# A change to a kernel

A Trainium2 kernel in raw Bass. Each change is traced through the code before it is run; then its result is given, and at the end why.

## The inputs

From the reference program:

~~~python
kernel_name = 'mk_flamingo_gated_d2_seqx_r4_fb84e5'
~~~

The reference program's inputs, by name, type and shape:

~~~text
x: float32 [16, 100, 512]
ctx_512: float32 [16, 361, 128]
g_xattn: float32 [2]
g_ffn: float32 [2]
L0_xattn_Wq: float32 [2048, 512]
L0_xattn_w_kc_q: float32 [16, 128, 384]
L0_xattn_w_kc_kv: float32 [16, 128, 128]
L0_xattn_W_qr: float32 [16, 384, 64]
L0_xattn_W_kr: float32 [16, 128, 64]
L0_xattn_Wo: float32 [512, 2048]
L0_ffn_w_gate: float32 [2048, 512]
L0_ffn_w_up: float32 [2048, 512]
L0_ffn_w_down: float32 [512, 2048]
L1_xattn_Wq: float32 [512, 512]
L1_xattn_Wkv_expand: float32 [1024, 128]
L1_xattn_Wout: float32 [512, 512]
L1_ffn_Wr: float32 [512, 7]
L1_ffn_br: float32 [7]
L1_ffn_gate_bias: float32 [7]
L1_ffn_Wup: float32 [7, 512, 512]
L1_ffn_bup: float32 [7, 512]
L1_ffn_Wgate: float32 [7, 512, 512]
L1_ffn_bgate: float32 [7, 512]
L1_ffn_Wdown: float32 [7, 512, 512]
L1_ffn_bdown: float32 [7, 512]
L1_ffn_Wsu: float32 [512, 512]
L1_ffn_bsu: float32 [512]
L1_ffn_Wsg: float32 [512, 512]
L1_ffn_bsg: float32 [512]
L1_ffn_Wsd: float32 [512, 512]
L1_ffn_bsd: float32 [512]
~~~

## The kernel

This version passes the check below. Parts that the changes do not touch are left out, as marked.

~~~python
from contextlib import ExitStack
import concourse.bass as bass
from concourse import mybir
from concourse.alu_op_type import AluOpType as ALU
F32 = mybir.dt.float32
F32R = mybir.dt.float32r
BF16 = mybir.dt.bfloat16
I32 = mybir.dt.int32
ACT = mybir.ActivationFunctionType
AX = mybir.AxisListType
B, S, D = 16, 100, 512
L, DC = 361, 128
# ... lines 13 to 21 left out
NT = 400
GB = NT // S
# ... lines 24 to 29 left out
class Core:
    def __init__(self, nc, ctx):
# ... lines 32 to 52 left out
        self.ps = ctx.enter_context(nc.psum_tensor("banks", [128, 8, 512], F32))
# ... lines 54 to 90 left out
def norm_rstd_dve(dve, core, std, rstd, tiles, earlier=0, all_rows=False):
    lo, hi = tiles.start, tiles.stop
    dve.wait_ge(std, earlier + 1)
    rows = slice(0, 128 if all_rows else S)
# ... lines 95 to 112 left out
def latent_attention(core, x_in, ctx_in, g_x, g_f, w_pack, rope_q, rope_k, w_ffn, w_quant, x_mid):
    nc, ps = core.nc, core.ps
    tag = "la_"
    RUNS = 2 * PAIRS
    with ExitStack() as own:
# ... lines 118 to 130 left out
        qh, ql = sb("q_high", [DK, 2, NT], F32R), sb("q_low", [DK, 2, NT], F32R)
        roped = sb("q_roped", [128, 2, 2, CB, NT])
        rank = sb("q_rank", [2 * R, NT])
# ... lines 134 to 162 left out
        m_psum, m_high, m_low = sem("wout_psum"), sem("wout_high"), sem("wout_low")
# ... lines 164 to 169 left out
        t_psum, t_out = sem("probs_t_psum"), sem("probs_t_out")
        v_psum, v_high, v_low = sem("ctx_psum"), sem("ctx_high"), sem("ctx_low")
        o_psum, o_add = sem("out_psum"), sem("out_added")
# ... lines 173 to 175 left out
        UNITS = 2 * (HT // NT)
# ... lines 177 to 186 left out
        T_BANK, V_BANK, O_BANK = 2, 4, 6
        C_BANKS = (5, O_BANK)
        B_BANKS = (3, 7)
        K_BANKS = ((T_BANK, O_BANK), B_BANKS)
        KV_BANKS = (T_BANK, V_BANK)
# ... lines 192 to 214 left out
        with nc.Block() as block:
            @block.sync
            def _(sp):
# ... lines 218 to 247 left out
                for n in range(2, RUNS + 1):
                    refill_sums(n - 1)
                    refill_signs(n - 2, slice(3, None))
                    if n == RUNS:
                        refill_signs(n - 1, slice(0, None))
                        continue
                    if n == PAIRS + 2:
                        sp.wait_ge(o_add, PAIRS * HB)
# ... lines 256 to 266 left out
                    refill_signs(n - 1, slice(0, 3))
                sp.wait_ge(q_out, 16 * len(chunks))
                for k in range(1, len(core.batches)):
                    sp.wait_ge(o_add, (RUNS - 1) * HB + core.batches[k].stop - HB)
# ... lines 271 to 274 left out
            def _(pool):
# ... lines 276 to 294 left out
                def rotate(half, batches):
                    src = raw_all[0:LC] if half else kv
                    half_d = DC // 2
                    pool.wait_ge(kv_loaded, 16 * (half + 1))
                    if half:
                        pool.wait_ge(tab_k, 32)
                    for b in batches:
                        i = half * HB + b
# ... lines 303 to 310 left out
                        if half:
# ... lines 312 to 344 left out
            def _(pe):
# ... lines 346 to 355 left out
                def turn_kv(n, b):
# ... lines 357 to 360 left out
                    elif n and b == 0:
                        pe.wait_ge(t_out, n * ITEMS)
# ... lines 363 to 369 left out
                def project(n, u, blocks=range(KC)):
# ... lines 371 to 375 left out
                    for k in blocks:
                        xs = slice(run * NT, (run + 1) * NT)
                        wc = slice(h * 128, (h + 1) * 128)
                        for j, (a, b) in enumerate(((wqh, xth), (wqh, xtl), (wql, xth))):
                            mm = pe.matmul(ps[:, u % 2, 0:NT], a[:, k, wc], b[:, k, xs],
# ... lines 381 to 383 left out
                def widen(n, u, c):
# ... lines 385 to 391 left out
                    wc = slice(h * CQ + c * 128, h * CQ + (c + 1) * 128)
                    for j, (a, b) in enumerate(((wch, qh), (wch, ql), (wcl, qh))):
                        mm = pe.matmul(ps[:, B_BANKS[k % 2], 0:NT], a[:, wc], b[:, u % 2, :],
                                       start=(j == 0), stop=(j == 2))
                    mm.then_inc(b_psum, 1)
                def narrow(n, run, part, parts):
# ... lines 398 to 404 left out
                    for j in range(part * each, (part + 1) * each):
                        v, c = STEPS[j]
                        for h in range(2):
                            mm = pe.matmul(ps[h * R:(h + 1) * R, C_BANKS[run], 0:NT], w["r"][:, j, h, :],
# ... lines 409 to 414 left out
                def absorb(n, run):
                    w = wview(n)
                    pe.wait_ge(c_done, n * (UNITS // 2) + run + 1)
                    for h in range(2):
                        pe.matmul(ps[:, K_BANKS[run][h], 0:NT], w["kr"][h * R:(h + 1) * R, :],
# ... lines 420 to 424 left out
                def scores(n, j):
# ... lines 426 to 429 left out
                    qs = slice(b * S, (b + 1) * S)
# ... lines 431 to 434 left out
                def turn_probs(n, j):
                    pe.wait_ge(s_norm, n * ITEMS + j + 1)
                    if j >= 1:
                        pe.wait_ge(t_out, n * ITEMS + j)
                    for c in range(LCN):
                        mm = pe.transpose(ps[0:LC, T_BANK, c * S:(c + 1) * S],
                                          prob[:, j % 4, c * LC:(c + 1) * LC], core.ident[0:S, 0:S])
                    mm.then_inc(t_psum, 1)
                def mix(n, b):
                    pe.wait_ge(t_out, n * ITEMS + 2 * b + 2)
                    if b >= 1:
                        pe.wait_ge(v_low, n * HB + b)
                    else:
                        pe.wait_ge(m_low, n * 2 + 1)
# ... lines 449 to 453 left out
                def out(n, b):
                    pe.wait_ge(v_low, n * HB + b + 1)
                    if b == 0:
                        pe.wait_ge(m_low, n * 2 + 2)
                    else:
                        pe.wait_ge(o_add, n * HB + b)
                    for h in range(2):
                        for j, (a, c) in enumerate(((ch, mh), (ch, ml), (cl, mh))):
                            mm = pe.matmul(ps[0:S, O_BANK, :], a[:, b % 2, h, :], c[:, h, :],
# ... lines 463 to 536 left out
            def _(act):
# ... lines 538 to 542 left out
                def x_split(t):
                    act.wait_ge(x_t, t + 1)
                    act.copy(xth[:, :, t % HB * S:(t % HB + 1) * S], bank_rows(B_BANKS[t % 2])).then_inc(x_high, 1)
                def kv_split(n, b):
                    act.wait_ge(kv_t, n // PAIRS * HB + b + 1)
                    act.copy(kvh[:, b, 0:L], ps[:, KV_BANKS[b % 2], 0:L]).then_inc(kv_high, 1)
                def high(n, u):
# ... lines 550 to 552 left out
                    act.copy(qh[:, u % 2, :], ps[:, u % 2, 0:NT]).then_inc(a_high, 1)
                def rank_out(n, run):
                    act.wait_ge(c_psum, n * (UNITS // 2) + run + 1)
                    act.copy(rank[:], ps[:, C_BANKS[run], 0:NT]).then_inc(c_done, 1)
                def qk_high(n, run):
                    for h in range(2):
                        act.wait_ge(k_psum, n * UNITS + 2 * run + h + 1)
                        act.copy(kh[:, h, run * NT:(run + 1) * NT],
                                 ps[:, K_BANKS[run][h], 0:NT]).then_inc(k_high, 1)
# ... lines 562 to 565 left out
                def std(half):
                    ts = slice(half * HB, (half + 1) * HB)
                    act.wait_ge(x_var, (half + 1) * HB)
# ... lines 569 to 584 left out
                def pair(n):
# ... lines 586 to 612 left out
                    for s in range(SLOTS):
# ... lines 614 to 622 left out
                        if s in range(MIX, MIX + ITEMS, 2):
# ... lines 624 to 627 left out
                            act.copy(ch[:, b % 2, :, :].rearrange("p h s -> p (h s)"),
                                     ps[:, V_BANK, 0:2 * S]).then_inc(v_high, 1)
                        if 2 <= s < ITEMS + 2:
# ... lines 631 to 635 left out
                            act.copy(probt[:, b % 2, :, j % 2, :],
                                     ps[0:LC, T_BANK, 0:LCN * S].rearrange("p (c s) -> p c s", c=LCN)
                                     ).then_inc(t_out, 1)
# ... lines 639 to 657 left out
                for w, high_part, _low in parts0:
                    act.copy(high_part, w).then_inc(w_high, 1)
# ... lines 660 to 675 left out
            def _(dve):
                def stats(t):
                    dve.bn_stats(core.stats[:, t, :], core.x[:, t, :]).then_inc(x_bn, 1)
                def variances(half):
                    for t in range(half * HB, (half + 1) * HB):
                        dve.wait_ge(x_bn, t + 1)
                        dve.bn_aggr(core.mv[:, t, :], core.stats[:, t, :]).then_inc(x_var, 1)
                def x_split(t):
                    dve.wait_ge(x_high, t + 1)
                    xs = slice(t % HB * S, (t % HB + 1) * S)
# ... lines 686 to 691 left out
                def low(n, u):
                    dve.wait_ge(a_high, n * UNITS + u + 1)
                    dve.tensor_tensor(ql[:, u % 2, :], ps[:, u % 2, 0:NT], qh[:, u % 2, :].bitcast(F32),
                                      ALU.subtract).then_inc(a_low, 1)
                def rope(n, u, c):
# ... lines 697 to 705 left out
                    for v in range(2):
                        dve.tensor_tensor(
                            roped[:, h, v, c, :].rearrange("p (b s) -> p b s", b=GB),
                            ps[:, B_BANKS[k % 2], 0:NT].rearrange("p (b s) -> p b s", b=GB),
# ... lines 710 to 715 left out
                def qk_low(n, run, h):
                    dve.wait_ge(k_high, n * UNITS + 2 * run + h + 1)
                    rs = slice(run * NT, (run + 1) * NT)
                    dve.tensor_tensor(kl[:, h, rs], ps[:, K_BANKS[run][h], 0:NT],
                                      kh[:, h, rs].bitcast(F32), ALU.subtract).then_inc(k_low, 1)
                def wout_low(n, h):
                    dve.wait_ge(m_high, n * 2 + h + 1)
                    dve.scalar_tensor_tensor(out=ml[:, h, :], in0=ps[:, 4 + h, :],
                                             scalar=core.gates[:, 0:1], in1=mh[:, h, :].bitcast(F32),
                                             op0=ALU.mult, op1=ALU.subtract).then_inc(m_low, 1)
# ... lines 726 to 746 left out
                def pair(n):
# ... lines 748 to 787 left out
                    for s in range(SLOTS):
# ... lines 789 to 812 left out
                        if s in range(OUT, OUT + ITEMS, 2):
# ... lines 814 to 816 left out
                            dve.tensor_tensor(x, x, ps[0:S, O_BANK, :], ALU.add).then_inc(o_add, 1)
# ... lines 818 to 852 left out
def quantised_ffn(core, w_quant, x_mid, x_next, shared, w_att, ctx_in):
    nc, ps = core.nc, core.ps
    tag = "qf_"
    GATE, UP, DOWN = range(3)
    with ExitStack() as own:
# ... lines 858 to 863 left out
        identb = sb("identity_bf16", [128, 128], BF16)
# ... lines 865 to 886 left out
        t_psum, t_out = sem("h_t_psum"), sem("h_t_out")
        o_psum, o_add = sem("out_psum"), sem("out_added")
# ... lines 889 to 893 left out
        def pst(half, n):
            return ps[:, 4 + half, :].bitcast(BF16)[:, 0:IC // 2 * n].rearrange("p (k s) -> p k s", k=IC // 2)
        def cols(t):
            return slice(t * 128, t * 128 + rows_of_tile(t))
        with nc.Block() as block:
            @block.sync
            def _(sp):
# ... lines 901 to 906 left out
                for t in range(PT):
                    sp.wait_ge(o_add, t + 1)
# ... lines 909 to 913 left out
            def _(pool):
                pool.memset(rnd[:], ROUND).then_inc(consts, 1)
                pool.tensor_copy(identb[:], core.ident[:]).then_inc(consts, 1)
# ... lines 917 to 933 left out
            def _(pe):
                def turn_x(t):
                    n = rows_of_tile(t)
                    pe.wait_ge(n_q, t + 1)
                    if t >= FIRST:
                        if t >= FIRST + 1:
                            pe.wait_ge(o_add, t - FIRST)
# ... lines 941 to 943 left out
                    for k in range(KC):
                        mm = pe.transpose(psx(t)[:, k, :], xq[0:n, t % 2, k * 128:(k + 1) * 128], identb[0:n, 0:n])
# ... lines 946 to 961 left out
                def turn(t):
                    n = rows_of_tile(t)
                    pe.wait_ge(h_q, t + 1)
                    for half in range(2):
                        if t:
                            pe.wait_ge(t_out, t * 2 + half - 1)
                        for k in range(IC // 2):
                            i = half * (IC // 2) + k
                            mm = pe.transpose(pst(half, n)[:, k, :], hq[0:n, t % 2, i * 128:(i + 1) * 128],
                                              identb[0:n, 0:n])
                        mm.then_inc(t_psum, 1)
                def narrow(t):
# ... lines 974 to 976 left out
                    if t >= 2:
                        pe.wait_ge(o_add, t - 1)
                    pe.wait_ge(x_done, min(PT, t + FIRST))
                    pe.wait_ge(t_out, t * 2 + 2)
# ... lines 981 to 999 left out
            def _(act):
# ... lines 1001 to 1005 left out
                def x_turned(t):
                    act.wait_ge(x_t, t + 1)
                    act.copy(xqt[:, :, cols(t)], psx(t)).then_inc(x_done, 1)
# ... lines 1009 to 1015 left out
                def turn(t):
                    n = rows_of_tile(t)
                    for half in range(2):
                        act.wait_ge(t_psum, t * 2 + half + 1)
                        if t >= 2:
                            act.wait_ge(o_psum, t - 1)
                        act.copy(hqt[:, t % 2, half * (IC // 2):(half + 1) * (IC // 2), 0:n], pst(half, n)).then_inc(t_out, 1)
# ... lines 1023 to 1051 left out
            def _(dve):
                def x_scales(t):
                    n = rows_of_tile(t)
                    k = slice(t, t + 1)
# ... lines 1056 to 1074 left out
                def widen(t, c):
                    n, par = rows_of_tile(t), t % 2
                    cs = slice(c * 512, (c + 1) * 512)
# ... lines 1078 to 1085 left out
                def h_scales(t):
                    n, par = rows_of_tile(t), t % 2
                    k = slice(par, par + 1)
# ... lines 1089 to 1104 left out
                def add(t):
# ... lines 1106 to 1108 left out
                    dve.scalar_tensor_tensor(out=x, in0=ps[0:n, 6 + t % 2, :], scalar=oscale[0:n, t % 2:t % 2 + 1],
                                             in1=x, op0=ALU.mult, op1=ALU.add).then_inc(o_add, 1)
                def batch_stats(g, half):
                    dve.wait_ge(core.rows_in[g], 16 * GB)
                    for b in range(2):
                        b += g * GB + 2 * half
# ... lines 1115 to 1139 left out
                        if c == 0 and FIRST <= t + FIRST - 1 < PT:
                            if t:
                                x_quantise(t + FIRST - 1)
                        if c == 1:
                            for g, steps in enumerate(((7, 8), (11, 12))):
                                if t - 1 in steps:
                                    batch_stats(g, steps.index(t - 1))
                    h_scales(t)
                    if t + FIRST < PT:
                        x_scales(t + FIRST)
                    if t:
                        add(t - 1)
                    h_quantise(t)
                batch_stats(1, 1)
                add(PT - 1)
    return wa
H1 = 16
HD = D // H1
HPB = 128 // HD
A_Q, A_O, A_K, A_V = 0, KC * D, 2 * KC * D, 2 * KC * D + D
A_ALL = A_V + D
FAR = -3.0e38
GROUPS = B // GB
VR = 6
PR = 5
class AttentionWeights:
    def __init__(self, core, ctx):
        self.all = core.sbuf("ca_weights", [128, A_ALL], F32, ctx, "right")[:]
        self.qh, self.ql, self.oh, self.ol = (core.sbuf("ca_" + n, [128, KC, D], F32R, ctx, "right")[:] for n in (
            "wq_high", "wq_low", "wo_high", "wo_low"))
        self.lat = core.sbuf("ca_latents", [128, B, DC], F32, ctx, "right")[:]
        self.loaded, self.lat_loaded = core.sem("ca_weights_in"), core.sem("ca_latents_in")
        self.high = core.sem("ca_weights_high")
    def load(self, sp, w_att, ctx_in):
        sp.dma_start(self.all, w_att).then_inc(self.loaded, 16)
        sp.dma_start(self.lat, ctx_in).then_inc(self.lat_loaded, 16)
    def split(self, pool, zero):
        pool.wait_ge(self.loaded, 16)
        for i, (high, low, at) in enumerate(((self.qh, self.ql, A_Q), (self.oh, self.ol, A_O))):
            hv, lv = (a.rearrange("p k d -> p (k d)") for a in (high, low))
            raw = self.all[:, at:at + KC * D]
            pool.tensor_tensor(hv, raw, zero[:, 0:1].to_broadcast([128, KC * D]), ALU.add).then_inc(self.high, 1)
            pool.wait_ge(self.high, i + 1)
            pool.tensor_tensor(lv, raw, hv.bitcast(F32), ALU.subtract)
        pool.wait_ge(self.lat_loaded, 16)
def causal_attention(core, wa, x_next):
    nc, ps = core.nc, core.ps
    tag = "ca_"
    with ExitStack() as own:
        def sb(name, shape, dt=F32):
            return core.sbuf(tag + name, shape, dt, own)
        def sem(name):
            return core.sem(tag + name)
        w, lat = wa.all, wa.lat[0:S]
        xn = sb("xn", [S, 2, D])
        xth, xtl = sb("xn_t_high", [128, KC, NT], F32R), sb("xn_t_low", [128, KC, NT], F32R)
        latt = sb("latents_t", [DC, B, S])
        qt = sb("q_t", [128, 2, KC, NT])
        kt = sb("k_t_by_head", [128, 2, KC, GB, 2, S])
        v = sb("values", [S, VR, D])
        p = sb("probs", [S, PR, HPB * S])
        pt = sb("probs_t", [S, 2, KC, HPB * S])
        oh, ol = sb("heads_high", [128, 2, KC, S], F32R), sb("heads_low", [128, 2, KC, S], F32R)
        mask = sb("mask", [S, S])
        maskb, identb = sb("mask_bf16", [S, 2, S], BF16), sb("identity_bf16", [S, S], BF16)
        even = sb("head_is_even", [128, 2])
        mx, sm, rs = sb("maxima", [S, 4, HPB]), sb("sums", [S, 4, HPB]), sb("rsums", [S, 4, HPB])
        mask_zero, consts, parity = sem("mask_zero"), sem("consts"), sem("parity")
        var, std, rstd = sem("mean_var"), sem("std"), sem("rstd")
        normed, x_t, x_high, x_low = sem("normed"), sem("x_transposed"), sem("x_high"), sem("x_low")
        l_t, l_out = sem("latents_transposed"), sem("latents_t_out")
        q_psum, q_out, k_psum, k_out = sem("q_psum"), sem("q_out"), sem("k_psum"), sem("k_out")
        v_psum, v_out = sem("v_psum"), sem("v_out")
        s_psum, s_max, s_sub, s_exp = sem("scores"), sem("scores_max"), sem("scores_less_max"), sem("scores_exp")
        s_sum, s_rec, s_norm = sem("exp_sum"), sem("rsum"), sem("probs_normed")
        t_psum, t_out = sem("probs_t_psum"), sem("probs_t_out")
        m_psum, m_high, m_low = sem("heads_psum"), sem("heads_high"), sem("heads_low")
        o_psum, o_add, n_bn, late_bn = sem("out_psum"), sem("out_added"), sem("new_bn"), sem("late_bn")
        LATE, LATE_AT = B - GB, 4
        ITEMS = B * KC
# ... lines 1220 to 1231 stand in the diff
            if kind == "k":
                return k_out, 2 * (g * KC + i + 1)
            if kind == "q":
                return q_out, g * KC + i + 1
            return v_out, g * GB + i + 1
        def front_at(s):
            return (s // NF + 1, s % NF) if s < NF * (GROUPS - 1) else None
        with nc.Block() as block:
            @block.sync
            def _(sp):
                for b in (LATE + 1, LATE + 2, LATE, LATE + 3):
                    core.load_rows(sp, x_next, b)
            @block.gpsimd
            def _(pool):
                pool.memset(mask[:], 0.0).then_inc(mask_zero, 1)
                pool.wait_ge(mask_zero, 1)
                pool.affine_select(out=mask[:], in_=mask[:], compare_op=ALU.is_ge, fill=FAR, base=0,
                                   pattern=[[-1, S]], channel_multiplier=1).then_inc(mask_zero, 1)
                pool.memset(even[:], 0.0).then_inc(parity, 1)
                pool.wait_ge(parity, 1)
                for h in range(HPB):
                    pool.memset(even[h * HD:(h + 1) * HD, h % 2:h % 2 + 1], 1.0).then_inc(consts, 1)
                    pool.wait_ge(consts, 1 + h)
                pool.wait_ge(mask_zero, 2)
                pool.tensor_copy(identb[:], core.ident[0:S, 0:S]).then_inc(consts, 1)
                for h in range(2):
                    pool.tensor_copy(maskb[:, h, :], mask[:]).then_inc(consts, 1)
                pool.wait_ge(rstd, 6)
                def norm(t):
                    if t >= 2:
                        pool.wait_ge(x_t, t - 1)
                    if t >= LATE:
                        pool.wait_ge(rstd, 12)
                    pool.tensor_scalar(xn[:, t % 2, :], core.x[:, t, :], core.rstd[:, t:t + 1],
                                       core.nmr[:, t:t + 1], ALU.mult, ALU.add).then_inc(normed, 1)
                def normalise(j):
                    pool.wait_ge(s_rec, j + 1)
                    k = p[:, j % PR, :].rearrange("p (h s) -> p h s", h=HPB)
                    pool.tensor_tensor(k, k, rs[:, j % 4, :].unsqueeze(2).to_broadcast([S, HPB, S]),
                                       ALU.mult).then_inc(s_norm, 1)
                for t in range(GB + 2):
                    norm(t)
                for s in range(SLOTS):
                    piece = front_at(s)
                    if piece and FRONT[piece[1]][0] == "x":
                        t = piece[0] * GB + FRONT[piece[1]][1] + 2
                        if t < min(B, (piece[0] + 1) * GB + 2):
                            norm(t)
                    if 1 <= s <= ITEMS:
                        normalise(s - 1)
            @block.tensor
            def _(pe):
                def front(g, k, n):
                    kind, i = FRONT[k]
                    bank = front_bank(n)
                    if n >= 2:
                        kind2, i2 = FRONT[(n - 2) % NF]
                        pe.wait_ge(*reader(kind2, (n - 2) // NF, i2))
                    if kind == "x":
                        t = g * GB + i
                        pe.wait_ge(normed, t + 1)
                        for c in range(KC):
                            mm = pe.transpose(ps[:, bank, c * S:(c + 1) * S], xn[:, t % 2, c * 128:(c + 1) * 128],
                                              core.ident[0:S, 0:S])
                        mm.then_inc(x_t, 1)
                    elif kind == "k":
                        pe.wait_ge(l_out, g + 1)
                        pe.matmul(ps[:, bank, 0:NT], w[:, A_K + i * 128:A_K + (i + 1) * 128],
                                  latt[:, g * GB:(g + 1) * GB, :].rearrange("p b s -> p (b s)"),
                                  start=True, stop=True).then_inc(k_psum, 1)
                    elif kind == "q":
                        pe.wait_ge(x_low, (g + 1) * GB)
                        for c in range(KC):
                            for j, (a, x) in enumerate(((wa.qh, xth), (wa.qh, xtl), (wa.ql, xth))):
                                mm = pe.matmul(ps[:, bank, 0:NT], a[:, c, i * 128:(i + 1) * 128], x[:, c, :],
                                               start=(c == 0 and j == 0), stop=(c == KC - 1 and j == 2))
                        mm.then_inc(q_psum, 1)
                    else:
                        pe.matmul(ps[0:S, bank, :], latt[:, g * GB + i, :], w[:, A_V:A_ALL],
                                  start=True, stop=True).then_inc(v_psum, 1)
                def scores(j):
                    b, c = j // KC, j % KC
# ... lines 1314 to 1343 stand in the diff
                            at = c * 128 + h * HD
                            mm = pe.matmul(ps[hp, M_BANK, c * S:(c + 1) * S], v[:, b % VR, at:at + HD],
                                      pt[:, b % 2, c, h * S:(h + 1) * S], start=True, stop=True)
# ... lines 1347 to 1354 stand in the diff
                                           start=(c == 0 and k == 0), stop=(c == KC - 1 and k == 2))
                    mm.then_inc(o_psum, 1)
                for g in range(GROUPS):
                    for t in range(GB):
                        mm = pe.transpose(ps[:, g, t * S:(t + 1) * S], lat[:, g * GB + t, :], core.ident[0:S, 0:S])
                    mm.then_inc(l_t, 1)
                pe.wait_ge(consts, 7)
                for k in range(NF):
                    front(0, k, k)
                pe.wait_ge(l_out, GROUPS)
                for s in range(SLOTS):
                    if s < ITEMS:
                        scores(s)
                    if 0 <= s - TURN_AT < ITEMS:
                        turn(s - TURN_AT)
                    if s >= MIX_AT and (s - MIX_AT) % KC == 0 and (s - MIX_AT) // KC < B:
                        mix((s - MIX_AT) // KC)
                    piece = front_at(s)
                    if piece:
                        front(piece[0], piece[1], NF + s)
                    if s >= OUT_AT and (s - OUT_AT) % KC == 0 and (s - OUT_AT) // KC < B:
                        out((s - OUT_AT) // KC)
            @block.scalar
            def _(act):
                def front(g, k, n):
                    kind, i = FRONT[k]
                    bank = front_bank(n)
                    if kind == "x":
                        t = g * GB + i
                        act.wait_ge(x_t, t + 1)
                        if g:
                            act.wait_ge(q_psum, g * KC)
                        act.copy(xth[:, :, i * S:(i + 1) * S],
                                 ps[:, bank, 0:KC * S].rearrange("p (c s) -> p c s", c=KC)).then_inc(x_high, 1)
                    elif kind == "k":
                        act.wait_ge(k_psum, g * KC + i + 1)
                        if g >= 2:
                            act.wait_ge(s_psum, (g - 1) * GB * KC)
                        for h in range(2):
                            act.activation(kt[:, g % 2, i, :, h, :],
                                           ps[:, bank, 0:NT].rearrange("p (b s) -> p b s", b=GB), ACT.Copy,
                                           scale=even[:, h:h + 1]).then_inc(k_out, 1)
                    elif kind == "q":
                        act.wait_ge(q_psum, g * KC + i + 1)
                        if g >= 2:
                            act.wait_ge(s_psum, (g - 1) * GB * KC)
                        act.activation(qt[:, g % 2, i, :], ps[:, bank, 0:NT], ACT.Copy,
                                       scale=float(HD) ** -0.5).then_inc(q_out, 1)
                    else:
                        b = g * GB + i
                        act.wait_ge(v_psum, b + 1)
                        if b >= VR:
                            act.wait_ge(m_psum, b - VR + 1)
                        act.copy(v[:, b % VR, :], ps[0:S, bank, :]).then_inc(v_out, 1)
                def turn(j):
                    b, c = j // KC, j % KC
# ... lines 1411 to 1417 stand in the diff
                def high(b):
                    act.wait_ge(m_psum, b + 1)
                    if b >= 2:
                        act.wait_ge(o_psum, b - 1)
                    act.activation(oh[:, b % 2].rearrange("p c s -> p (c s)"), ps[:, M_BANK, 0:KC * S], ACT.Copy,
                                   scale=core.gates[:, 1:2]).then_inc(m_high, 1)
                def root(lo, hi):
                    act.wait_ge(var, hi)
                    act.activation(core.std[:, lo:hi], core.mv[:, lo:hi, 1], ACT.Sqrt,
                                   bias=core.eps[0:S, 0:1]).then_inc(std, 1)
                root(0, LATE)
                act.wait_ge(consts, 7)
                for g in range(GROUPS):
                    act.wait_ge(l_t, g + 1)
                    act.copy(latt[:, g * GB:(g + 1) * GB, :].rearrange("p b s -> p (b s)"),
                             ps[:, g, 0:NT]).then_inc(l_out, 1)
                for k in range(NF):
                    front(0, k, k)
                for s in range(SLOTS):
                    piece = front_at(s - 1) if s else None
                    if piece:
                        front(piece[0], piece[1], NF + s - 1)
                    if 0 <= s - TURN_AT < ITEMS:
                        turn(s - TURN_AT)
                    if s < ITEMS:
                        exp(s)
                    if s == LATE_AT + GB:
                        root(LATE, B)
                    if s >= MIX_AT and (s - MIX_AT) % KC == 0 and (s - MIX_AT) // KC < B:
                        high((s - MIX_AT) // KC)
            @block.vector
            def _(dve):
                def front(g, k, n):
                    kind, i = FRONT[k]
                    bank = front_bank(n)
                    if kind == "x":
                        dve.wait_ge(x_high, g * GB + i + 1)
                        dve.tensor_tensor(xtl[:, :, i * S:(i + 1) * S],
                                          ps[:, bank, 0:KC * S].rearrange("p (c s) -> p c s", c=KC),
# ... lines 1457 to 1463 stand in the diff
                    dve.wait_ge(s_max, j + 1)
                    if j >= PR:
                        dve.wait_ge(t_psum, j - PR + 1)
                    dve.tensor_tensor(p[:, j % PR, :].rearrange("p (b h s) -> p b h s", b=2, h=2), banks,
                                      mx[:, j % 4, :].rearrange("p (b h) -> p b h", b=2).unsqueeze(3)
                                      .to_broadcast([S, 2, 2, S]), ALU.subtract).then_inc(s_sub, 1)
                def sums(j):
                    dve.wait_ge(s_exp, j + 1)
                    if j >= 4:
                        dve.wait_ge(s_norm, j - 3)
                    dve.tensor_reduce(sm[:, j % 4, :], p[:, j % PR, :].rearrange("p (h s) -> p h s", h=HPB), AX.X,
                                      ALU.add).then_inc(s_sum, 1)
                    dve.wait_ge(s_sum, j + 1)
                    dve.reciprocal(rs[:, j % 4, :], sm[:, j % 4, :]).then_inc(s_rec, 1)
                def low(b):
                    dve.wait_ge(m_high, b + 1)
                    dve.scalar_tensor_tensor(out=ol[:, b % 2].rearrange("p c s -> p (c s)"),
                                             in0=ps[:, M_BANK, 0:KC * S], scalar=core.gates[:, 1:2],
                                             in1=oh[:, b % 2].rearrange("p c s -> p (c s)").bitcast(F32),
                                             op0=ALU.mult, op1=ALU.subtract).then_inc(m_low, 1)
                def add(b):
                    dve.wait_ge(o_psum, b + 1)
                    dve.tensor_tensor(core.x[:, b, :], core.x[:, b, :], ps[0:S, O_BANK, :], ALU.add).then_inc(o_add, 1)
                def stats(t):
                    dve.bn_stats(core.stats[:, t, :], core.x[:, t, :]).then_inc(late_bn, 1)
                def spread(t):
                    dve.bn_aggr(core.mv[:, t, :], core.stats[:, t, :]).then_inc(var, 1)
                dve.wait_ge(core.rows_in[2], 16 * GB)
                for t in range(LATE - GB, LATE):
                    stats(t)
                dve.wait_ge(late_bn, GB)
                for t in range(LATE):
                    spread(t)
                norm_rstd_dve(dve, core, std, rstd, range(LATE))
                for k in range(NF):
                    front(0, k, k)
                for s in range(SLOTS):
                    if s < ITEMS:
                        less_max(s)
                    if s == LATE_AT:
                        dve.wait_ge(core.rows_in[3], 16 * GB)
                    if LATE_AT <= s < LATE_AT + GB:
                        stats(LATE + s - LATE_AT)
                    if s == LATE_AT + GB:
                        dve.wait_ge(late_bn, 2 * GB)
                        for t in range(LATE, B):
                            spread(t)
                    if s == LATE_AT + GB + 1:
                        norm_rstd_dve(dve, core, std, rstd, range(LATE, B), 1)
                    if 1 <= s <= ITEMS:
                        sums(s - 1)
                    piece = front_at(s - 1) if s else None
                    if piece:
                        front(piece[0], piece[1], NF + s - 1)
                    if s >= MIX_AT and (s - MIX_AT) % KC == 0 and (s - MIX_AT) // KC < B:
                        low((s - MIX_AT) // KC)
                    if s >= OUT_AT and (s - OUT_AT) % KC == 0 and (s - OUT_AT) // KC < B:
                        add((s - OUT_AT) // KC)
                    if s >= STATS_AT and (s - STATS_AT) % KC == 0:
                        b = (s - STATS_AT) // KC
                        dve.wait_ge(o_add, b + 1)
                        dve.bn_stats(core.stats[:, b, :], core.x[:, b, :]).then_inc(n_bn, 1)
E = 7
EA = E + 1
MATS = 3
UP, GATE, DOWN = range(MATS)
BT = 128
BN = 2 * BT
N_TOK = B * S
ROWS = N_TOK + BT
SH_TILES = -(-N_TOK // BT)
SH = -(-SH_TILES // 2)
RB = E + (2 * N_TOK - E) // BN
RT = 2 * RB
BLOCKS = SH + RB
YS = 8
PGW = 64 + EA
XR = 6
def tiles_of(j):
    return SH_TILES - 2 * (SH - 1) if j == SH - 1 else 2
# ... lines 1544 to 1549 left out
def expert_ffn(core, w_exp, b_exp, b_down, w_router, b_router, order, tokens, out):
    nc, ps = core.nc, core.ps
# ... lines 1552 to 1554 left out
    with ExitStack() as own:
# ... lines 1556 to 1570 left out
        XT = 2 * KC * NT
        xt = yflat[:, 0:XT].rearrange("p (g k n) -> p g k n", g=2, k=KC)
        lt = [a.rearrange("p (g n) -> p g n", g=2) for a in (yflat[0:EA, XT:XT + 2 * NT], gflat[0:EA, 0:2 * NT])]
# ... lines 1574 to 1583 left out
        both, earlier = sb("chosen", [S, B, E]), sb("earlier_in_tile", [S, B, E])
        top = sb("top", [S, B])
        before, ones = sb("before", [S, S]), sb("ones", [S, 128])
# ... lines 1587 to 1649 left out
        with nc.Block() as block:
# ... lines 1651 to 1706 left out
            def _(act):
                def high(v, m):
# ... lines 1709 to 1716 left out
                    act.copy(wh[:, m, :], raw[:, m, :]).then_inc(w_high[m], 1)
# ... lines 1718 to 1723 left out
                def turned(t):
# ... lines 1725 to 1728 left out
                    act.copy(xt[:, g % 2, :, t % GB * S:(t % GB + 1) * S],
                             ps[:, t % 4, 0:KC * S].rearrange("p (k s) -> p k s", k=KC)).then_inc(x_out[0], 1)
                def logits(g):
                    act.wait_ge(x_routed, g + 1)
                    act.copy(lt[g // 2][:, g % 2, :], ps[0:EA, 4 + g % 2, 0:NT]).then_inc(lt_out, 1)
                def block_high(j):
                    act.wait_ge(t_psum, j + 1)
                    act.copy(xbh[:, j % 2, :, 0:width(j)], turnb(width(j))).then_inc(xb_high, 1)
# ... lines 1737 to 1744 left out
                def gate(j):
                    n = width(j)
                    for c in range(KC + 1):
# ... lines 1748 to 1752 left out
                        if c >= 1:
                            act.wait_ge(g_mul, j * KC + c)
                            act.copy(gh[:, c - 1, 0:n], gm[:, c - 1, 0:n]).then_inc(g_high, 1)
                def turn_probs(half):
                    for k in range(2):
                        act.wait_ge(pg_t, 2 * half + k + 1)
                        act.copy(pgt[:, 8 * half + 4 * k:8 * half + 4 * k + 4, :].rearrange("p t s -> p (t s)"),
# ... lines 1760 to 2068 left out
            def _(pe):
# ... lines 2070 to 2133 left out
                def turn_probs(half):
                    if half == 0:
# ... lines 2136 to 2139 left out
                    for t in range(8 * half, 8 * half + 8):
# ... lines 2141 to 2160 left out
                def route(g):
# ... lines 2162 to 2165 left out
                    for k in range(KC):
                        mm = pe.matmul(ps[0:EA, 4 + g % 2, 0:NT], wr[:, k, :], xt[:, g % 2, k, :],
# ... lines 2168 to 2211 left out
        core = Core(nc, ctx)
# ... lines 2213 to 2226 left out
    return (np.repeat(np.sin(f), 2, axis=-1).astype(np.float32),
            np.repeat(np.cos(f), 2, axis=-1).astype(np.float32))
def layouts(np, inputs):
# ... lines 2230 to 2240 left out
    arrays["ctx_rows"] = np.stack([rows128(half) for half in c], 0)
# ... lines 2242 to 2296 left out
~~~

## The check

Each version is built for the chip and then run in the instruction-level simulator with its race detector on. The run must end, and the outputs must be finite and agree with the reference within bounds. A version can fail by a data race, a semaphore race, a deadlock, NaN or inf, wrong values, a read of memory that it has not written, or a refusal by the build. The simulator fills memory that was never written with NaN and refuses most reads of bytes that still belong to an earlier tile. The race detector takes semaphore waits and drains, with what follows from them, as order. Queue order serves between TensorE's matmuls and transposes, except in the row-tile case below; on another engine it does not order a compute instruction's write after an earlier compute instruction's read, whatever the distance. It also counts as data races, when nothing orders them, two engines on one PSUM bank and 32-partition quadrant, reads included; two matmuls from different row tiles of one tiling mode into one bank and quadrant; and two Pool instructions in which different Q7 cores both read or both write the same 16 partitions, the cores being counted from each operand's start partition. A wait on an engine's compute instruction covers its earlier compute instructions. Most reads of SBUF or PSUM bytes last written under another tensor's name are refused, padding included.

## Change 1, to the kernel above

~~~diff
--- before.py
+++ after.py
@@ -1220,12 +1220,15 @@
         TURN_AT, MIX_AT, OUT_AT = 3, 7, 9
         STATS_AT = OUT_AT + 2
         SLOTS = ITEMS + STATS_AT - KC + 1
-        T_BANK, M_BANK, O_BANK = 2, 4, 5
+        T_BANK, M_BANK = 4, 5
+        O_BANK = M_BANK
         FRONT = [("x", 0), ("x", 1), ("x", 2), ("x", 3), ("k", 0), ("k", 1), ("q", 0), ("k", 2),
                  ("q", 1), ("k", 3), ("q", 2), ("v", 0), ("q", 3), ("v", 1), ("v", 2), ("v", 3)]
         NF = len(FRONT)
         def front_bank(k):
             return 6 + k % 2
+        def score_banks(j):
+            return slice(j % 2 * 2, j % 2 * 2 + 2)
         def reader(kind, g, i):
             if kind == "x":
                 return x_low, g * GB + i + 1
@@ -1314,30 +1317,30 @@
                     g = b // GB
                     pe.wait_ge(q_out, g * KC + c + 1)
                     pe.wait_ge(k_out, 2 * (g * KC + c + 1))
-                    if j >= 1:
-                        pe.wait_ge(s_sub, j)
+                    if j >= 2:
+                        pe.wait_ge(s_sub, j - 1)
                     for r in range(2):
                         half = slice(r * 64, (r + 1) * 64)
-                        pe.matmul(ps[0:S, r, 0:2 * S], qt[half, g % 2, c, b % GB * S:(b % GB + 1) * S],
+                        pe.matmul(ps[0:S, score_banks(j), 0:2 * S][:, r, :], qt[half, g % 2, c, b % GB * S:(b % GB + 1) * S],
                                   kt[half, g % 2, c, b % GB, :, :].rearrange("p h s -> p (h s)"),
                                   start=True, stop=False)
                     for r in range(2):
-                        mm = pe.matmul(ps[0:S, r, 0:2 * S], identb[:], maskb[:].rearrange("p h s -> p (h s)"),
+                        mm = pe.matmul(ps[0:S, score_banks(j), 0:2 * S][:, r, :], identb[:], maskb[:].rearrange("p h s -> p (h s)"),
                                        start=False, stop=True)
                     mm.then_inc(s_psum, 1)
                 def turn(j):
                     pe.wait_ge(s_norm, j + 1)
-                    if j >= 2:
-                        pe.wait_ge(t_out, j - 1)
+                    if j >= 1:
+                        pe.wait_ge(t_out, j)
                     for h in range(HPB):
-                        mm = pe.transpose(ps[0:S, T_BANK + j % 2, h * S:(h + 1) * S], p[:, j % PR, h * S:(h + 1) * S],
+                        mm = pe.transpose(ps[0:S, T_BANK, h * S:(h + 1) * S], p[:, j % PR, h * S:(h + 1) * S],
                                           core.ident[0:S, 0:S])
                     mm.then_inc(t_psum, 1)
                 def mix(b):
                     pe.wait_ge(t_out, (b + 1) * KC)
                     pe.wait_ge(v_out, b + 1)
                     if b >= 1:
-                        pe.wait_ge(m_low, b)
+                        pe.wait_ge(o_add, b)
                     for c in range(KC):
                         for h in range(HPB):
                             hp = slice(h * HD, (h + 1) * HD)
@@ -1347,8 +1350,6 @@
                     mm.then_inc(m_psum, 1)
                 def out(b):
                     pe.wait_ge(m_low, b + 1)
-                    if b >= 1:
-                        pe.wait_ge(o_add, b)
                     for c in range(KC):
                         for k, (a, m) in enumerate(((oh, wa.oh), (oh, wa.ol), (ol, wa.oh))):
                             mm = pe.matmul(ps[0:S, O_BANK, :], a[:, b % 2, c, :], m[:, c, :],
@@ -1411,7 +1412,7 @@
                     act.wait_ge(t_psum, j + 1)
                     if b >= 2:
                         act.wait_ge(m_psum, b - 1)
-                    act.copy(pt[:, b % 2, c, :], ps[0:S, T_BANK + j % 2, 0:NT]).then_inc(t_out, 1)
+                    act.copy(pt[:, b % 2, c, :], ps[0:S, T_BANK, 0:NT]).then_inc(t_out, 1)
                 def exp(j):
                     act.wait_ge(s_sub, j + 1)
                     act.activation(p[:, j % PR, :], p[:, j % PR, :], ACT.Exp).then_inc(s_exp, 1)
@@ -1457,7 +1458,7 @@
                                           xth[:, :, i * S:(i + 1) * S].bitcast(F32), ALU.subtract).then_inc(x_low, 1)
                 def less_max(j):
                     four = "p b (h s) -> p b h s"
-                    banks = ps[0:S, 0:2, 0:2 * S].rearrange(four, h=2)
+                    banks = ps[0:S, score_banks(j), 0:2 * S].rearrange(four, h=2)
                     dve.wait_ge(s_psum, j + 1)
                     dve.tensor_reduce(mx[:, j % 4, :].rearrange("p (b h) -> p b h", b=2), banks, AX.X,
                                       ALU.max).then_inc(s_max, 1)
~~~

### Trace

1. The hunks in order.
- Constants: `T_BANK, M_BANK = 4, 5` and `O_BANK = M_BANK`. The transposed probabilities take bank 4, and heads and output share bank 5. New `score_banks(j)` gives banks 0-1 for even j and 2-3 for odd j.
- `scores`: the wait goes from `s_sub >= j` to `s_sub >= j - 1`, and the output goes to `ps[0:S, score_banks(j), 0:2 * S][:, r, :]`.
- `turn` on TensorE: one bank instead of two, and the wait becomes `t_out >= j`.
- `mix`: `m_low >= b` becomes `o_add >= b`.
- `out`: the `o_add` wait is gone.
- ScalarE `turn`: reads `T_BANK`.
- `less_max`: reads `score_banks(j)`.

2. Operand shapes. `score_banks(0)` is slice(0, 2), `score_banks(1)` is slice(2, 4) and `score_banks(2)` is slice(0, 2) again. Indexing the view with `[:, r, :]` gives [100, 200] at bank 2(j%2)+r. That is 800 bytes, inside one 2 KiB bank. Indexing an access pattern a second time also occurs in `psx(t)[:, k, :]`. The VectorE view is [100, 2, 2, 100] as before, only its base moves. Each instruction has one PSUM tensor input. All of this is legal.

3. First use of banks 2 and 3. Before the slots, latents are transposed into `ps[:, g, t * S:(t + 1) * S]` for g = 0..3, and ScalarE reads each bank before `l_out`. Could scores(1) overwrite bank 2 or 3 under that read? TensorE executes `pe.wait_ge(l_out, GROUPS)` before slot 0, so all four copies have finished. The front pieces use banks 6 and 7 only. No overlap there.

4. Reuse of score banks.
- j=0 and j=1 have no `s_sub` wait, and write banks 0-1 and 2-3.
- j=2 waits for `s_sub >= 1`: the subtraction of item 0 is complete, and it followed the maximum of item 0 through `s_max >= 1`. Both readers of banks 0-1 are done.
- j=33 waits for 32, so item 31, the last user of banks 2-3, is read out. j=63 waits for 62, covering item 61.

While VectorE reads item j, TensorE can at most write item j+1, in the other pair. No bank is shared by the two engines.

5. Accumulation and row tiles in scores. For r=0 the operand rows are 0:64, for r=1 they are 64:128, and the outputs go to different banks. A given bank always receives the same r: banks 0 and 2 take r=0, banks 1 and 3 take r=1. So two 64-row tiles never meet in one bank. The mask matmul (100 rows, `start=False`) follows in each bank. The PSUM page of the Trainium skill says that a first matmul clears the bits of its own bank only, so the start in bank 2(j%2)+1 leaves the neighbouring sum alone. Columns 0:200 of all four written quadrants have their bits set by the start matmul. The mask adds correctly.

6. What did the stronger `s_sub` wait carry for others? `less_max(j)` overwrites `mx[:, j % 4]`, last read by the subtraction of j-4. VectorE queue order does not serve as write-after-read order. Now `s_psum >= j+1` follows `s_sub >= j-1`, which means item j-2 is subtracted. For j=4, item 2 is covered and so is item 0. The slack shrinks from j-1 to j-2, still past j-4.

`p[:, j % PR, :]` is guarded by `t_psum >= j - PR + 1`: at j=5 it needs 1, so turn(0) is complete. That turn waited for `s_norm >= 1`, behind the exp and the sum of item 0. `sm` and `rs` are guarded by `s_norm >= j - 3`. ScalarE's rewrites of `qt` and `kt` for g>=2 wait for `s_psum` counts, which still mean completed score matmuls. Nothing else hangs on the removed count.

7. Bank 4. TensorE turn(0) waits only for `s_norm >= 1`. No other instruction in this block names bank 4 now; the heads moved to bank 5. turn(1) waits for `t_out >= 1`, the ScalarE copy of item 0. turn(30) waits for 30 and turn(63) waits for 63. ScalarE copies item j after `t_psum >= j+1`. Writer and reader strictly alternate.

8. Does the tighter `t_out` wait form a cycle? TensorE slot s does turn(s-3), needing ScalarE turn(s-4), which stands in ScalarE slot s-1 before exp(s-1). That needs `t_psum >= s-3`, from TensorE slot s-1, and at most front piece s-2. ScalarE must also have passed exp(s-2), which needs `less_max(s-2)`; VectorE there waits for `t_psum >= s-6` and scores(s-2), all earlier TensorE work. Slot 3: turn(0), no `t_out` wait. Slot 4: turn(1) needs turn(0) copied in ScalarE slot 3. Dependencies point to earlier work, so progress holds.

9. Bank 5, walked in order.
- b=0: mix(0) at slot 7 writes 128 partitions by 400 columns. high(0) reads after `m_psum >= 1`, low(0) after `m_high >= 1`. out(0) at slot 9 waits for `m_low >= 1`, so both reads are complete, then writes 0:100 by 512. add(0) reads after `o_psum >= 1`.
- b=1: mix(1) at slot 11 waits for `o_add >= 1`, so add(0) has read the output. high(1) waits for `m_psum >= 2`, hence cannot meet add(0) in the bank.
- b=15: mix at slot 67 waits for `o_add >= 15`, out at 69 waits for `m_low >= 16`, add at 69 within 72 slots.

Is the `m_low >= b` removed from mix still implied? `o_add >= b` needs `o_psum >= b`, so out(b-1) ran after `m_low >= b`. Is the `o_add >= b` removed from out implied? out(b) follows mix(b), which executed that wait on the same engine. Both hold.

10. Contents of bank 5. mix uses `start=True, stop=True` on each piece, so each overwrites and stale output bits do not matter. Its four heads write different column tiles with the same 100-row operand, so row tiles do not differ. out starts at c=0, k=0, clearing the bits of all four quadrants, then accumulates eleven more matmuls with no mix between them. The values are as before. `oh` and `ol` slots are still guarded by `o_psum >= b - 1` in `high`.

11. Can mix(b) waiting for `o_add` deadlock? TensorE slot 7+4b needs add(b-1) at VectorE slot 5+4b. VectorE needs scores(5+4b), the exp of item 4+4b, normalisation counts and front piece 4+4b, all issued before TensorE slot 7+4b. high(b-1) and low(b-1) sit in slot 3+4b. For b=1, VectorE slot 9 includes `norm_rstd_dve(..., 1)`, fed by ScalarE's `root(LATE, B)` in slot 8, whose `var` comes from VectorE slot 8; ScalarE gets there through exp(8), needing only scores(8). Pool reaches its `rstd >= 12` wait at slot 18 only. There is no cycle.

12. Semaphore ownership. `s_sub` and `o_add` are raised by VectorE alone and `t_out` by ScalarE alone, each in sequence. The changed waits have thresholds met by one determined increment.

13. Weighing. No fault came out of the printed lines; the interior of `norm_rstd_dve` is left out but unchanged. The riskiest new access is mix(b) writing bank 5, shared with the output sum; `pe.wait_ge(o_add, b)` closes it one way and `pe.wait_ge(m_low, b + 1)` in `out` the other. The forecast is a pass.

Verdict before the run: it passes the check (chance of passing: 95 in 100).

### Result

The version passed the check. It also gave the right result on a Trainium2 chip.

## Why change 1 passed

A near version failed with a data race:

~~~text
PsumBankConflict: PSUM bank conflict (core 0): DVE READ(banks) and the earlier PE WRITE(banks) both use PSUM bank 0, partitions 0-31, and nothing orders them: the earlier instruction is PE instruction #5480 and engine DVE is only synchronized with PE instructions through #5473.
Prior Instruction I-15577 :  PE Matmult out=[dt.float32@banks_set+256:[[4096, 100], [1, 200]]] in=[dt.bfloat16@ca_mask_bf16_set:[[200, 100], [1, 200]], dt.bfloat16@ca_identity_bf16_set:[[100, 100], [1, 100]]] start_tensor_calc=False stop_tensor_calc=True tile_size=(128, 128) tile_position=(0, 0) 
[cut]
~~~

From that version to this one (the hunks that bear on the fault; one other is left out):

~~~diff
--- before.py
+++ after.py
@@ -1221,5 +1221,6 @@
         STATS_AT = OUT_AT + 2
         SLOTS = ITEMS + STATS_AT - KC + 1
-        T_BANK, M_BANK, O_BANK = 2, 4, 5
+        T_BANK, M_BANK = 4, 5
+        O_BANK = M_BANK
         FRONT = [("x", 0), ("x", 1), ("x", 2), ("x", 3), ("k", 0), ("k", 1), ("q", 0), ("k", 2),
                  ("q", 1), ("k", 3), ("q", 2), ("v", 0), ("q", 3), ("v", 1), ("v", 2), ("v", 3)]
@@ -1227,6 +1228,6 @@
         def front_bank(k):
             return 6 + k % 2
-        def score_cols(j):
-            return slice(j % 2 * 256, j % 2 * 256 + 2 * S)
+        def score_banks(j):
+            return slice(j % 2 * 2, j % 2 * 2 + 2)
         def reader(kind, g, i):
             if kind == "x":
@@ -1321,17 +1322,17 @@
                     for r in range(2):
                         half = slice(r * 64, (r + 1) * 64)
-                        pe.matmul(ps[0:S, r, score_cols(j)], qt[half, g % 2, c, b % GB * S:(b % GB + 1) * S],
+                        pe.matmul(ps[0:S, score_banks(j), 0:2 * S][:, r, :], qt[half, g % 2, c, b % GB * S:(b % GB + 1) * S],
                                   kt[half, g % 2, c, b % GB, :, :].rearrange("p h s -> p (h s)"),
                                   start=True, stop=False)
                     for r in range(2):
-                        mm = pe.matmul(ps[0:S, r, score_cols(j)], identb[:], maskb[:].rearrange("p h s -> p (h s)"),
+                        mm = pe.matmul(ps[0:S, score_banks(j), 0:2 * S][:, r, :], identb[:], maskb[:].rearrange("p h s -> p (h s)"),
                                        start=False, stop=True)
                     mm.then_inc(s_psum, 1)
                 def turn(j):
                     pe.wait_ge(s_norm, j + 1)
-                    if j >= 2:
-                        pe.wait_ge(t_out, j - 1)
+                    if j >= 1:
+                        pe.wait_ge(t_out, j)
                     for h in range(HPB):
-                        mm = pe.transpose(ps[0:S, T_BANK + j % 2, h * S:(h + 1) * S], p[:, j % PR, h * S:(h + 1) * S],
+                        mm = pe.transpose(ps[0:S, T_BANK, h * S:(h + 1) * S], p[:, j % PR, h * S:(h + 1) * S],
                                           core.ident[0:S, 0:S])
                     mm.then_inc(t_psum, 1)
@@ -1340,5 +1341,5 @@
                     pe.wait_ge(v_out, b + 1)
                     if b >= 1:
-                        pe.wait_ge(m_low, b)
+                        pe.wait_ge(o_add, b)
                     for c in range(KC):
                         for h in range(HPB):
@@ -1350,6 +1351,4 @@
                 def out(b):
                     pe.wait_ge(m_low, b + 1)
-                    if b >= 1:
-                        pe.wait_ge(o_add, b)
                     for c in range(KC):
                         for k, (a, m) in enumerate(((oh, wa.oh), (oh, wa.ol), (ol, wa.oh))):
@@ -1460,5 +1459,5 @@
                 def less_max(j):
                     four = "p b (h s) -> p b h s"
-                    banks = ps[0:S, 0:2, score_cols(j)].rearrange(four, h=2)
+                    banks = ps[0:S, score_banks(j), 0:2 * S].rearrange(four, h=2)
                     dve.wait_ge(s_psum, j + 1)
                     dve.tensor_reduce(mx[:, j % 4, :].rearrange("p (b h) -> p b h", b=2), banks, AX.X,
~~~

The risky edit is letting TensorE run one item ahead of VectorE: `scores(j)` now waits only for `pe.wait_ge(s_sub, j - 1)`, so item j may be written while `less_max(j-1)` still reads. What keeps this right is `return slice(j % 2 * 2, j % 2 * 2 + 2)`: item j-1 is in the other pair of banks, and the wait covers item j-2, the last user of this pair.

The near version has the same wait but parts the items by columns, `slice(j % 2 * 256, j % 2 * 256 + 2 * S)`, inside banks 0 and 1. Its message names a mask matmul at `banks_set+256`, the odd item's half of bank 0, against a VectorE read of bank 0 synchronized with PE only through #5473, before #5480. The read is likely that of `less_max` for the preceding even item; the message does not name it. Different columns do not help: the message states the conflict by bank and partitions, and the PSUM page of the Trainium skill says disjoint columns of one bank and quadrant still collide.

Two pairs need banks 2 and 3, so the transposes shrink to bank 4 under `pe.wait_ge(t_out, j)`, and heads and output share bank 5. There `pe.wait_ge(o_add, b)` in `mix` and `pe.wait_ge(m_low, b + 1)` in `out` order each writer after the other's readers.

The trace in hindsight. The forecast was right. Step 4 decided it: item 2 needs `s_sub >= 1` and item 33 needs 32, and TensorE can be only one item ahead, in the other pair. Steps 7 and 9 close the single transpose bank and shared bank 5; step 6 rightly recounts the `mx` reuse, item 2 covered at j=4 where item 0 is needed. Recounted: 72 slots, `mix` at 67 and `out` at 69 for b=15, Pool's `rstd >= 12` wait at slot 18, twelve output matmuls. One clause of step 11 is too narrow: exp(8) needs more than scores(8), because `less_max(8)` also waits for `t_psum >= 4` and ScalarE's turn(5), before it in slot 8, waits for `t_psum >= 6`. Both counts come from TensorE slots up to 8, before the `mix` at slot 11, so the conclusion stands. The pass settles the doubts of steps 8 and 11 about cycles through the tighter waits. Step 13 notes that part of `norm_rstd_dve` is left out; no finding rests on it.

To carry over. When a wait is loosened so that a PSUM producer may run one item ahead of its reader, check that the two items lie in different banks or quadrants, not only in different columns of one bank and quadrant, and that every bank freed for this has its new sharers ordered both ways.
